# A change to a kernel

A Trainium2 kernel in Tile. Each change is traced through the code before it is run; then its result is given, and at the end why.

## The inputs

The reference program's inputs, by name, type and shape:

~~~text
x: float32 [16, 1024, 64]
adj: float32 [16, 1024, 1024]
nodemask: bool [16, 1024]
L0_gnn_W1: float32 [64, 128]
L0_gnn_b1: float32 [128]
L0_gnn_W2: float32 [128, 64]
L0_gnn_b2: float32 [64]
L2_gnn_W_qkv: float32 [1536, 64]
L2_gnn_W_proj: float32 [64, 512]
L2_gnn_b_proj: float32 [64]
L2_gnn_W_gamma: float32 [2, 64]
L2_gnn_b_gamma: float32 [2]
L3_gnn_weight: float32 [64, 64]
L3_gnn_bias: float32 [64]
~~~

## The kernel

This version passes the check below.

~~~python
from contextlib import ExitStack
import concourse.bass as bass
import concourse.tile as tile
from concourse import mybir
from concourse._compat import with_exitstack
from concourse.masks import make_identity
F32 = mybir.dt.float32
BF = mybir.dt.bfloat16
HP = mybir.dt.float16
I32 = mybir.dt.int32
I16 = mybir.dt.int16
U8 = mybir.dt.uint8
AF = mybir.ActivationFunctionType
OP = mybir.AluOpType
AX = mybir.AxisListType
PSUM = bass.MemoryType.PSUM
DRAM = bass.MemoryType.DRAM
P = 128
EPS = 1e-5
T_THRESH = 10
TAUW = (0.25, 0.5, 0.25)
NQ = 6
NBK = 64
BKW = 16
KHI = 65536.0
TOP = 2.0 ** 23
MID = 1600.0
LOW = 2048.0
@with_exitstack
def tile_preln_adj_stack(
    ctx: ExitStack,
    tc: tile.TileContext,
    x: bass.AP,
    adj: bass.AP,
    nodemask: bass.AP,
    W1: bass.AP,
    b1: bass.AP,
    W2: bass.AP,
    b2: bass.AP,
    WqkvT: bass.AP,
    WprojT: bass.AP,
    b_proj: bass.AP,
    WgT: bass.AP,
    b_gamma: bass.AP,
    W3: bass.AP,
    b3: bass.AP,
    out: bass.AP,
):
    nc = tc.nc
    B, N, D = x.shape
    C = N // P
    H = 8
    HD = W1.shape[1]
    NH = N // 512
    NG = D // 8
    SCALE = float(D) ** -0.5
    const = ctx.enter_context(tc.tile_pool(name="const", bufs=1))
    dram = ctx.enter_context(tc.tile_pool(name="dram", bufs=2, space=DRAM))
    ps = ctx.enter_context(tc.tile_pool(name="ps", bufs=1, space=PSUM))
    def a4(name, shape=(P, N), dt=F32):
        return sb.tile(list(shape), dt, tag="a4", bufs=5, name=name)
    def tb(name, shape, dt):
        return sb.tile(list(shape), dt, tag="tb", bufs=6, name=name)
    def a2(name, shape=(P, 512), dt=F32):
        return sb.tile(list(shape), dt, tag="a2", bufs=4, name=name)
    def pa(name, shape=(P, 512), dt=F32):
        return ps.tile(list(shape), dt, tag="pa", bufs=4, name=name)
    def b4(name, shape=(P, N), dt=F32):
        return sb.tile(list(shape), dt, tag="b4", bufs=2, name=name)
    def b2_(name, shape=(P, 512), dt=F32):
        return sb.tile(list(shape), dt, tag="b2", bufs=3, name=name)
    def pb(name, shape=(P, 512), dt=F32):
        return ps.tile(list(shape), dt, tag="pb", bufs=2, name=name)
    def small(name, shape, dt=F32, bufs=3):
        return sb.tile(list(shape), dt, tag="s_" + name, bufs=bufs, name=name)
    scr = ctx.enter_context(ExitStack())
    scrp = scr.enter_context(tc.tile_pool(name="scr", bufs=1))
    def sc(name, shape=(P, P), dt=F32):
        return scrp.tile(list(shape), dt, name=name)
    scr_i = sc("scr_i", (P, 5, P), I32)
    scr_f = sc("scr_f", (P, 3, P))
    identf = const.tile([P, P], F32, name="identf")
    make_identity(nc, identf)
    ident = const.tile([P, P], BF, name="ident")
    nc.vector.tensor_copy(ident, identf)
    identh = const.tile([P, P], HP, name="identh")
    nc.vector.tensor_copy(identh, identf)
    rev_i = sc("rev_i", (P, N), I32)
    nc.gpsimd.iota(rev_i, pattern=[[1, N]], base=0, channel_multiplier=0)
    rev_a = sc("rev_a", (P, N), I32)
    rev_b = sc("rev_b", (P, N), I32)
    nc.vector.memset(rev_a, 0)
    for b_ in range(N.bit_length() - 1):
        up = N.bit_length() - 2 - 2 * b_
        nc.vector.tensor_scalar(
            rev_b, rev_i, 1 << b_, abs(up), op0=OP.bitwise_and,
            op1=OP.logical_shift_left if up >= 0 else OP.logical_shift_right,
        )
        nc.vector.tensor_tensor(rev_a, rev_a, rev_b, OP.bitwise_or)
    rev = sc("rev", (P, N), HP)
    nc.vector.tensor_copy(rev, rev_a)
    rev_d = dram.tile([P, N], HP, name="rev_d")
    nc.sync.dma_start(rev_d, rev)
    not_i = const.tile([P, P], BF, name="not_i")
    nc.vector.tensor_scalar(not_i, identf, -1.0, 1.0, op0=OP.mult, op1=OP.add)
    fmp_i = scr_i[:, 0, :]
    nc.gpsimd.iota(fmp_i, pattern=[[1, P]], base=0, channel_multiplier=-1)
    fmp = scr_f[:, 0, :]
    nc.vector.tensor_copy(fmp, fmp_i)
    dif_k = const.tile([P, P], BF, name="dif_k")
    nc.vector.scalar_tensor_tensor(dif_k, fmp, 2.0, identf, op0=OP.is_equal, op1=OP.subtract)
    nc.vector.tensor_scalar(dif_k, dif_k, KHI, None, op0=OP.mult)
    nc.vector.memset(dif_k[:, 0:2], 0.0)
    less_h = const.tile([P, P], HP, name="less_h")
    nc.vector.tensor_scalar(less_h, identf, -LOW, None, op0=OP.mult)
    prow_i = scr_i[:, 1, :]
    nc.gpsimd.iota(prow_i, pattern=[[0, P]], base=0, channel_multiplier=1)
    fcol_i = scr_i[:, 2, :]
    nc.gpsimd.iota(fcol_i, pattern=[[1, P]], base=0, channel_multiplier=0)
    par_i = scr_i[:, 3, :]
    sel_w = const.tile([P, 2, 2 * BKW], HP, name="sel_w")
    nc.vector.tensor_scalar(par_i, prow_i, 1, None, op0=OP.bitwise_and)
    par = const.tile([P, 2], F32, name="par")
    nc.vector.tensor_copy(par[:, 1:2], par_i[:, 0:1])
    nc.vector.tensor_scalar(par[:, 0:1], par[:, 1:2], -1.0, 1.0, op0=OP.mult, op1=OP.add)
    for c2 in range(2):
        cols = slice(c2 * BKW, (c2 + 1) * BKW)
        for i, w in enumerate((1.0, LOW)):
            nc.vector.tensor_scalar(
                sel_w[:, i, cols], fcol_i[:, :BKW], 0.0, w, op0=OP.mult, op1=OP.add
            )
            nc.vector.tensor_scalar(sel_w[:, i, cols], sel_w[:, i, cols], par[:, c2 : c2 + 1], None, op0=OP.mult)
    def bits_reversed(x, bits, n, name):
        r, u = sc(name + "_r", (P, n), I32), sc(name + "_u", (P, n), I32)
        nc.vector.memset(r, 0)
        for i in range(bits):
            up = bits - 1 - 2 * i
            nc.vector.tensor_scalar(
                u, x, 1 << i, abs(up), op0=OP.bitwise_and,
                op1=OP.logical_shift_left if up >= 0 else OP.logical_shift_right,
            )
            nc.vector.tensor_tensor(r, r, u, OP.bitwise_or)
        return r
    pblk = scr_i[:, 3, :]
    same = scr_f[:, 1, :]
    fblk = scr_i[:, 4, :]
    nc.vector.tensor_scalar(fblk, fcol_i, 4, None, op0=OP.logical_shift_right)
    fpl = sc("fpl", (P, P), I32)
    nc.vector.tensor_scalar(fpl, fcol_i, 15, None, op0=OP.bitwise_and)
    fplr = bits_reversed(fpl, 4, P, "fpl")
    ppl = sc("ppl", (P, P), I32)
    nc.vector.tensor_scalar(ppl, prow_i, 15, None, op0=OP.bitwise_and)
    pplr = bits_reversed(ppl, 4, P, "ppl")
    nc.vector.tensor_scalar(pblk, prow_i, 4, None, op0=OP.logical_shift_right)
    nc.vector.tensor_tensor(same, pblk, fblk, OP.is_equal)
    to30 = const.tile([P, 1], I32, name="to30")
    nc.vector.tensor_scalar(to30, pplr[:, 0:1], -1.0, 30.0, op0=OP.mult, op1=OP.add)
    tri = scr_f[:, 2, :]
    nc.vector.tensor_tensor(tri, pplr, fplr, OP.is_le)
    nc.vector.tensor_tensor(tri, tri, same, OP.mult)
    nc.vector.tensor_scalar(tri, tri, 0.5, None, op0=OP.mult)
    nth = const.tile([P, P], BF, name="nth")
    nc.vector.scalar_tensor_tensor(nth, identf, -32.0, tri, op0=OP.mult, op1=OP.add)
    less_k = const.tile([P, P], BF, name="less_k")
    nc.vector.tensor_scalar(less_k, identf, -1.0 / KHI, None, op0=OP.mult)
    sel_t = const.tile([P, 2, 32], F32, name="sel_t")
    nc.vector.memset(sel_t, 0.0)
    for i in range(2):
        nc.vector.tensor_tensor(sel_t[:, i, 8 * i : 8 * i + 8], pblk[:, 0:8], fcol_i[:, 0:8], OP.is_equal)
    sel_c = const.tile([P, 2 * (D - 8) + 8], F32, name="sel_c")
    nc.vector.memset(sel_c, 0.0)
    nc.vector.tensor_scalar(pblk, prow_i, 7, None, op0=OP.bitwise_and)
    nc.vector.tensor_tensor(sel_c[:, D - 8 : D], pblk[:, 0:8], fcol_i[:, 0:8], OP.is_equal)
    tab_d = const.tile([P, 2, P], F32, name="tab_d")
    fbk = sc("fbk", (P, P), I32)
    nc.vector.tensor_scalar(fbk, fcol_i, 1, None, op0=OP.logical_shift_right)
    pbk = sc("pbk", (P, P), I32)
    nc.vector.tensor_scalar(pbk, prow_i, 63, None, op0=OP.bitwise_and)
    pbkr = bits_reversed(pbk, 6, P, "pbk")
    for e in range(2):
        nc.vector.tensor_tensor(tab_d[:, e, :], fbk, pbkr, OP.is_equal)
    nc.vector.tensor_scalar(pbkr, pbkr, 1.0, None, op0=OP.add)
    fnx = sc("fnx", (P, P))
    nc.vector.tensor_tensor(fnx, fbk, pbkr, OP.is_equal)
    nc.vector.tensor_scalar(pbk, prow_i, 6, None, op0=OP.logical_shift_right)
    for e in range(2):
        nc.vector.tensor_tensor(tab_d[:, e, :], tab_d[:, e, :], fnx, OP.subtract)
        ph_ = sc("ph_", (P, P))
        nc.vector.tensor_scalar(ph_, pbk, float(e), None, op0=OP.is_equal)
        nc.vector.tensor_tensor(tab_d[:, e, :], tab_d[:, e, :], ph_, OP.mult)
    ident2 = const.tile([P, D], F32, name="ident2")
    nc.vector.tensor_tensor(ident2, identf[:, :D], identf[:, D:], OP.add)
    ones = const.tile([P, P], BF, name="ones")
    nc.vector.memset(ones, 1.0)
    iota_b = const.tile([P, NBK, 2], BF, name="iota_b")
    nc.vector.tensor_copy(iota_b.rearrange("p b s -> p (b s)"), fbk)
    one_i = const.tile([P, 1], I32, name="one_i")
    nc.vector.memset(one_i, 1)
    mid_c = const.tile([P, 3], F32, name="mid_c")
    nc.vector.memset(mid_c[:, 0:1], MID)
    nc.vector.memset(mid_c[:, 1:2], MID * LOW)
    nc.vector.memset(mid_c[:, 2:3], -MID)
    sel_q = const.tile([P, NQ, 2 * BKW], BF, name="sel_q")
    for q in range(NQ):
        nc.vector.tensor_scalar(
            sel_q[:, q, :], prow_i[:, : 2 * BKW], float(q), KHI, op0=OP.is_equal, op1=OP.mult
        )
    nc.vector.memset(sel_q[32:33], TOP)
    q_half = const.tile([P, 2], I32, name="q_half")
    nc.vector.tensor_scalar(q_half[:, 0:1], prow_i[:, 0:1], 1, None, op0=OP.logical_shift_right)
    nc.vector.tensor_scalar(q_half[:, 1:2], prow_i[:, 0:1], 1, None, op0=OP.bitwise_and)
    q_tau = const.tile([P, 1], F32, name="q_tau")
    nc.vector.tensor_scalar(q_tau, q_half[:, 0:1], 1.0, None, op0=OP.add)
    q_add = const.tile([P, 1], F32, name="q_add")
    nc.vector.tensor_scalar(q_add, q_half[:, 1:2], 3.0, None, op0=OP.mult)
    nc.vector.memset(q_tau[32:33], 0.0)
    nc.vector.memset(q_add[32:33], 4.0)
    r_tau = const.tile([P, 1], F32, name="r_tau")
    w_one = const.tile([P, 1], F32, name="w_one")
    w_frac = const.tile([P, 1], F32, name="w_frac")
    rq_i = const.tile([P, 3], I32, name="rq_i")
    rq_f = const.tile([P, 3], F32, name="rq_f")
    nc.vector.tensor_scalar(rq_i[:, 0:1], prow_i[:, 0:1], 5, None, op0=OP.logical_shift_right)
    nc.vector.tensor_scalar(
        rq_i[:, 1:2], prow_i[:, 0:1], 3, 3, op0=OP.logical_shift_right, op1=OP.bitwise_and
    )
    nc.vector.tensor_scalar(rq_f[:, 0:1], rq_i[:, 1:2], 4.0, rq_i[:, 0:1], op0=OP.mult, op1=OP.add)
    nc.vector.memset(r_tau, 0.0)
    nc.vector.memset(w_one, 0.0)
    nc.vector.memset(w_frac, 0.0)
    for q in range(NQ):
        wt = TAUW[q // 2]
        for dst, val in (
            (r_tau, q // 2 + 1.0), (w_one, (1 - q % 2) * wt), (w_frac, (2 * (q % 2) - 1) * wt / 4)
        ):
            nc.vector.tensor_scalar(
                rq_f[:, 1:2], rq_f[:, 0:1], float(q), val, op0=OP.is_equal, op1=OP.mult
            )
            nc.vector.tensor_tensor(dst, dst, rq_f[:, 1:2], OP.add)
    at = const.tile([P, C, NBK + 1, 2], BF, name="at")
    nc.vector.memset(at, 0.0)
    w1 = const.tile([P, HD], F32, name="w1")
    for s in range(2):
        nc.sync.dma_start(w1[s * D : (s + 1) * D, :], W1)
    w2 = const.tile([HD, D], F32, name="w2")
    nc.sync.dma_start(w2, W2)
    b1c = const.tile([HD, 1], F32, name="b1c")
    nc.sync.dma_start(b1c, b1.rearrange("(h o) -> h o", o=1))
    wqkv = const.tile([P, 3 * H * D], F32, name="wqkv")
    nc.sync.dma_start(wqkv[:D, :], WqkvT)
    nc.sync.dma_start(wqkv[D:, : H * D], WqkvT[:, : H * D])
    wproj = const.tile([P, 4, 2, D], F32, name="wproj")
    nc.vector.memset(wproj, 0.0)
    for e in range(2):
        rows = slice(e * D, (e + 1) * D)
        nc.sync.dma_start(
            wproj[rows, :, e, :], WprojT.rearrange("(k p) o -> p k o", p=P)[rows]
        )
    wg = const.tile([D, 2], F32, name="wg")
    nc.sync.dma_start(wg, WgT)
    w3 = const.tile([D, D], F32, name="w3")
    nc.sync.dma_start(w3, W3)
    def row(src, n, name):
        t = const.tile([P, n], F32, name=name)
        nc.sync.dma_start(t, src.rearrange("(o n) -> o n", o=1).to_broadcast([P, n]))
        return t
    b2r = row(b2, D, "b2r")
    bpr = row(b_proj, D, "bpr")
    bgr = row(b_gamma, 2, "bgr")
    b3r = row(b3, D, "b3r")
    scr.close()
    sb = ctx.enter_context(tc.tile_pool(name="sb", bufs=1))
    mk_u = a2("mk_u", (B * C, P), U8)
    nc.sync.dma_start(mk_u, nodemask.rearrange("b (c p) -> (b c) p", p=P))
    mk_f = a2("mk_f", (B * C, P))
    nc.vector.tensor_scalar(mk_f, mk_u, 0.0, None, op0=OP.not_equal)
    mk_p = pa("mk_p", (P, B * C))
    nc.tensor.transpose(mk_p, mk_f, identf[: B * C, : B * C])
    mask = const.tile([P, B * C], F32, name="mask")
    nc.vector.tensor_copy(mask, mk_p)
    def bc(ap, shape):
        return ap.to_broadcast(list(shape))
    def act(out_, in_, func=AF.Copy, **kw):
        nc.scalar.activation(out_, in_, func, **kw)
    def norm_relu(xr, h, t2):
        sh = [P, C, D]
        mean = small("mean", [P, C])
        nc.vector.tensor_reduce(mean, xr, AX.X, OP.add)
        nc.vector.tensor_scalar(mean, mean, 1.0 / D, None, op0=OP.mult)
        d = t2("d", (P, C, D))
        nc.vector.tensor_tensor(d, xr, bc(mean[:, :, None], sh), OP.subtract)
        sq = t2("sq", (P, C, D))
        act(sq, d, AF.Square)
        ve = small("ve", [P, C])
        nc.vector.tensor_reduce(ve, sq, AX.X, OP.add)
        nc.vector.tensor_scalar(ve, ve, 1.0 / D, EPS, op0=OP.mult, op1=OP.add)
        sd = small("sd", [P, C])
        act(sd, ve, AF.Sqrt)
        r = small("r", [P, C])
        nc.vector.reciprocal(r, sd)
        e = small("e", [P, C])
        nc.vector.tensor_tensor(e, r, r, OP.mult)
        nc.vector.tensor_tensor(e, e, ve, OP.mult)
        nc.vector.tensor_scalar(e, e, -0.5, 1.5, op0=OP.mult, op1=OP.add)
        nc.vector.tensor_tensor(r, r, e, OP.mult)
        nc.vector.scalar_tensor_tensor(h, d, 0.0, bc(r[:, :, None], sh), op0=OP.max, op1=OP.mult)
    def to_cols(h, hT, rows):
        n = h.shape[2]
        for s in range(NH):
            pt = pb("pt", (n, 4, P))
            for c in range(4):
                nc.tensor.transpose(pt[:, c, :], h[:, 4 * s + c, :], identf)
            nc.scalar.copy(hT[rows, s * 512 : (s + 1) * 512], pt[rows].rearrange("d c p -> d (c p)"))
    def chunk_cols(ad, name):
        aT = sb.tile([P, C, P], F32, tag="bt", bufs=2, name=name)
        for s in range(2):
            pt = pb("pcols", (P, 4, P))
            for c in range(4):
                j = 4 * s + c
                nc.tensor.transpose(pt[:, c, :], ad[:, j * P : (j + 1) * P], identf)
            nc.scalar.copy(aT[:, 4 * s : 4 * s + 4, :], pt)
        return aT
    def adj_rows(b, c):
        ad = sb.tile([P, N], F32, tag="adj", bufs=3, name="ad")
        nc.sync.dma_start(ad, adj[b, c * P : (c + 1) * P, :])
        return ad
    def dilate(b):
        rems = [tb("rem", (P, 2, N), BF) for _ in range(C // 2)]
        valid = sb.tile([P, C, N], BF, tag="valid", bufs=1, name="valid")
        for c in range(C):
            blk = slice(c * P, (c + 1) * P)
            nb = sb.tile([P, N], BF, tag="cw", bufs=9, name="nb")
            nc.vector.tensor_scalar(nb, adj_rows(b, c), 0.0, None, op0=OP.is_gt)
            nc.vector.tensor_tensor(nb[:, blk], nb[:, blk], not_i, OP.mult)
            cum = sb.tile([P, N], HP, tag="cw", bufs=9, name="cumn")
            nc.vector.tensor_tensor_scan(cum, nb, nb, 0.0, OP.add, OP.max)
            m = cum[:, N - 1 : N]
            do = small("do", [P, 1])
            nc.vector.tensor_scalar(
                do, m, float(T_THRESH), mask[:, b * C + c : b * C + c + 1], op0=OP.is_gt, op1=OP.mult
            )
            mi = small("mi", [P, 1], I32)
            nc.vector.tensor_scalar(mi, m, 1.0, None, op0=OP.add)
            nc.vector.tensor_scalar(mi, mi, 1, None, op0=OP.logical_shift_right)
            sk = small("sk", [P, 3])
            nc.vector.tensor_scalar(sk[:, 0:1], mi, 1.0, do, op0=OP.add, op1=OP.mult)
            nc.vector.tensor_scalar(sk[:, 1:2], sk[:, 0:1], -1.5, 1.5, op0=OP.mult, op1=OP.add)
            nc.vector.tensor_scalar(sk[:, 2:3], sk[:, 0:1], 0.5, -0.5, op0=OP.mult, op1=OP.add)
            act(cum, cum, AF.Abs, bias=sk[:, 1:2])
            rem = rems[c // 2][:, c % 2, :]
            nc.vector.tensor_scalar(rem, cum, sk[:, 2:3], None, op0=OP.is_equal)
            nc.vector.tensor_tensor(rem, rem, nb, OP.mult)
            nc.vector.tensor_tensor(nb, nb, rem, OP.subtract)
            nc.vector.tensor_tensor(nb[:, blk], nb[:, blk], ident, OP.add)
            pt = pa("pv", (P, C, P), BF)
            for j in range(C):
                nc.tensor.transpose(pt[:, j, :], nb[:, j * P : (j + 1) * P], ident)
            nc.scalar.copy(valid[:, :, blk], pt)
            yield 8.0
        for j in range(C):
            nc.vector.tensor_tensor(valid[:, j, :], valid[:, j, :], rems[j // 2][:, j % 2, :], OP.is_gt)
        yield valid
    def ranks(V):
        L = N.bit_length() - 1
        F = V
        steps = []
        for l in range(L):
            for k in range(l, -1, -1):
                steps.append((l, k))
        half = N // 2
        def sides(X, l, k):
            st = 1 << (L - 1 - k)
            v = X.rearrange("p (u two s) -> p u two s", two=2, s=st)
            lo, hi = v[:, :, 0, :], v[:, :, 1, :]
            return lo, (hi[:, ::-1, :] if k == l else hi), hi
        def like(X, k):
            return X.rearrange("p (u s) -> p u s", s=1 << (L - 1 - k))
        md = dram.tile([(len(steps) + 1) // 2, P, 2, half], HP, name="md")
        for n, (l, k) in enumerate(steps):
            G = sb.tile([P, N], F32, tag="a4", bufs=5, name="sv")
            lo, hi, _ = sides(F, l, k)
            olo, _, ohi = sides(G, l, k)
            if n % 2 == 0:
                m = sb.tile([P, 2, half], HP, tag="cw", bufs=9, name="sm")
            nc.vector.tensor_tensor(like(m[:, n % 2, :], k), lo, hi, OP.is_gt)
            nc.vector.tensor_tensor(olo, lo, hi, OP.min)
            nc.vector.tensor_tensor(ohi, lo, hi, OP.max)
            if n % 2 == 1 or n == len(steps) - 1:
                nc.sync.dma_start(md[n // 2, :, : n % 2 + 1, :], m[:, : n % 2 + 1, :])
            F = G
            yield 1.6
        vs = dram.tile([P, N], F32, name="vs_d")
        nc.sync.dma_start(vs, F)
        R = sb.tile([P, N], HP, tag="v", bufs=8, name="rev")
        nc.sync.dma_start(R, rev_d)
        last = (len(steps) - 1) // 2
        def fetch(i):
            m = sb.tile([P, 2, half], HP, tag="cw", bufs=9, name="sb")
            w = min(2, len(steps) - 2 * i)
            nc.sync.dma_start(m[:, :w, :], md[i, :, :w, :])
            return m
        back = [fetch(i) for i in range(last, last - 3, -1)]
        for n in range(len(steps) - 1, -1, -1):
            l, k = steps[n]
            if n % 2 == 1 or n == len(steps) - 1:
                m = back.pop(0)
                if n // 2 >= 3:
                    back.append(fetch(n // 2 - 3))
            G = sb.tile([P, N], HP, tag="v", bufs=8, name="sr")
            lo, _, hi = sides(R, l, k)
            olo, ohi, _ = sides(G, l, k)
            d = sb.tile([P, half], HP, tag="d1", bufs=2, name="sd")
            nc.vector.tensor_tensor(like(d, k), hi, lo, OP.subtract)
            nc.vector.tensor_tensor(d, d, m[:, n % 2, :], OP.mult)
            nc.vector.tensor_tensor(olo, lo, like(d, k), OP.add)
            nc.vector.tensor_tensor(ohi, hi, like(d, k), OP.subtract)
            R = G
            yield 1.6
        pt = pa("pr", (P, C, P), HP)
        for j in range(C):
            nc.tensor.transpose(pt[:, j, :], R[:, j * P : (j + 1) * P], identh)
        rs = a2("rs", (P, C, P), HP)
        nc.scalar.copy(rs, pt)
        rk = dram.tile([P, C, P], HP, name="rk_d")
        nc.sync.dma_start(rk, rs)
        yield rk, vs
    def places(rk):
        ri = a2("ri", (P, C, D), I32)
        nc.vector.tensor_copy(ri, rk)
        bi = a2("bi", (P, C, D), I32)
        nc.vector.tensor_scalar(bi, ri, 4, None, op0=OP.logical_shift_right)
        bk = sb.tile([P, C, D], BF, tag="bk", bufs=1, name="bk")
        nc.vector.tensor_copy(bk, bi)
        ti = a2("ti", (P, C, D), I32)
        nc.vector.tensor_scalar(ti, ri, 15, None, op0=OP.bitwise_and)
        tj = a2("tj", (P, C, D), I32)
        nc.vector.tensor_tensor(tj, bc(one_i[:, :, None], [P, C, D]), ti, OP.logical_shift_left)
        pw = sb.tile([P, C, D], BF, tag="pw", bufs=1, name="pw")
        nc.vector.tensor_copy(pw, tj)
        return bk, pw
    def positions(valid):
        m1 = a4("m1", dt=I16)
        for t in range(NH):
            pm = pa("pm")
            for j in range(C):
                nc.tensor.matmul(
                    pm, ones, valid[:, j, t * 512 : (t + 1) * 512], start=j == 0, stop=j == C - 1
                )
            nc.vector.tensor_scalar(m1[:, t * 512 : (t + 1) * 512], pm, -1.0, None, op0=OP.add)
        krow = sb.tile([P, NQ, N], HP, tag="krow", bufs=1, name="krow")
        for ti in range(3):
            for up in range(2):
                n = a4("n", dt=I16)
                nc.vector.tensor_scalar(n, m1, ti + 1.0, 3.0 * up, op0=OP.mult, op1=OP.add)
                nc.vector.tensor_scalar(n, n, 2, None, op0=OP.logical_shift_right)
                nc.scalar.copy(krow[:, 2 * ti + up, :], n)
        n6 = a4("n6", dt=I16)
        nc.vector.tensor_scalar(n6, m1, q_tau, q_add, op0=OP.mult, op1=OP.add)
        nc.vector.tensor_scalar(n6, n6, 2, None, op0=OP.logical_shift_right)
        kq = sb.tile([P, N], HP, tag="kq", bufs=1, name="kq")
        nc.scalar.copy(kq, n6)
        nr = a4("nr", dt=I16)
        nc.vector.tensor_scalar(nr, m1, r_tau, None, op0=OP.mult)
        nc.vector.tensor_scalar(nr, nr, 3, None, op0=OP.bitwise_and)
        coef = sb.tile([P, N], BF, tag="coef", bufs=1, name="coef")
        nc.vector.tensor_scalar(coef, nr, w_frac, w_one, op0=OP.mult, op1=OP.add)
        return krow, kq, coef
    def sorted_table(s, vs):
        rows = slice(s * D, (s + 1) * D)
        u = a4("u", (P, 8, D))
        pt = pa("put", (P, 8, D))
        for q in range(8):
            nc.tensor.transpose(pt[:, q, :], vs[rows, q * P : (q + 1) * P], identf[rows, rows])
        nc.scalar.copy(u, pt)
        df = a4("df", (P, D // 2, 2, 8, 2))
        for e in range(2):
            pd = pa("pd", (P, 8, D // 2, 2))
            nc.tensor.matmul(pd, tab_d[:, e, :], u, start=True, stop=True)
            for c2 in range(2):
                nc.vector.tensor_scalar(
                    df[:, :, c2, :, e], pd[:, :, :, c2].rearrange("p q c -> p c q"),
                    par[:, c2 : c2 + 1], None, op0=OP.mult,
                )
        tab = sb.tile([P, 3, D // 2, 2 * BKW], BF, tag="tab", bufs=1, name="tab")
        df = df.rearrange("p c s q e -> p (c s q e)")
        for i in range(3):
            part = tab[:, i].rearrange("p c k -> p (c k)")
            nc.vector.tensor_copy(part, df)
            if i < 2:
                nc.vector.tensor_tensor(df, df, part, OP.subtract)
        return tab
    def pair_weights(c0, bk, pw):
        sh = [P, C, NBK, 2]
        ib = bc(iota_b[:, None, :, :], sh)
        b_ = bc(bk[:, :, None, c0 : c0 + 2], sh)
        cw = sb.tile(sh, BF, tag="cw", bufs=9, name="cw")
        nc.vector.tensor_tensor(cw, ib, b_, OP.is_gt)
        eq = a2("eq", sh, BF)
        nc.vector.tensor_tensor(eq, ib, b_, OP.is_equal)
        nc.vector.tensor_tensor(at[:, :, 1:, :], eq, bc(pw[:, :, None, c0 : c0 + 2], sh), OP.mult)
        dw = sb.tile(sh, BF, tag="cw", bufs=9, name="dw")
        nc.vector.tensor_tensor(dw, at[:, :, 1:, :], at[:, :, :NBK, :], OP.subtract)
        return cw, dw
    def group(g, t, bk, pw, valid, weights):
        hs = slice(t * 512, (t + 1) * 512)
        cum = tb("cum", (P, 4, 512), HP)
        c1 = tb("c1", (P, 4, 512), HP)
        c0 = tb("c0", (P, 4, 512), HP)
        yield cum, c1, c0
        def low_part(pp, pw_, hi):
            nc.tensor.matmul(pw_, less_h, hi, start=False, stop=True, skip_group_check=True)
            act(c0[:, pp, :], pw_, AF.Identity, bias=mid_c[:, 1:2])
        late = None
        for pp in range(4):
            if t == 0:
                weights[pp] = pair_weights(8 * g + 2 * pp, bk, pw)
            cw, dw = (w.rearrange("p c b s -> p c (b s)") for w in weights[pp])
            pc = pa("pc")
            for j in range(C):
                nc.tensor.matmul(pc, cw[:, j, :], valid[:, j, hs], start=j == 0, stop=j == C - 1)
            nc.scalar.copy(cum[:, pp, :], pc)
            if late is not None:
                low_part(*late)
            pw_ = pa("pword")
            for j in range(C):
                nc.tensor.matmul(pw_, dw[:, j, :], valid[:, j, hs], start=j == 0, stop=False, skip_group_check=True)
            nc.tensor.matmul(pw_, dif_k, cum[:, pp, :], start=False, stop=False, skip_group_check=True)
            hi = sb.tile([P, 512], HP, tag="d1", bufs=2, name="hi")
            act(hi, pw_, AF.Identity, bias=mid_c[:, 0:1], scale=1.0 / LOW)
            act(c1[:, pp, :], hi, AF.Identity, bias=mid_c[:, 2:3])
            late = (pp, pw_, hi)
            yield None
        low_part(*late)
        yield None
    def picks(bk, pw, valid, tab, krow, kq, coef, z):
        weights = {}
        steps = [(g, t, q) for g in range(NG) for t in range(NH) for q in range(NQ)]
        tables = {}
        def make(g, t):
            gen = group(g, t, bk, pw, valid, weights)
            tables[g, t] = next(gen)
            return gen
        coming = make(0, 0)
        for _ in coming:
            yield 4.0
        coming = iter(())
        state = {}
        vs_of = {}
        def compare(n):
            g, t, q = steps[n]
            hs = slice(t * 512, (t + 1) * 512)
            cum, c1, c0 = tables[g, t]
            le = a4("le", (P, 4, 512), HP)
            nc.vector.tensor_tensor(
                le, cum, bc(krow[:, q : q + 1, hs], [P, 4, 512]), OP.is_le
            )
            wb = a4("wb", (P, 4, 512), HP)
            nc.vector.tensor_tensor(wb, le, c1, OP.mult)
            wa = a4("wa", (P, 4, 512), HP)
            nc.vector.tensor_tensor(wa, le, c0, OP.mult)
            val = pa("val")
            for i in range(3):
                for pp in range(4):
                    nc.tensor.matmul(
                        val[32 * pp : 32 * pp + 32, :], tab[:, i, 4 * g + pp, :], le[:, pp, :],
                        start=i == 0, stop=i == 2, tile_position=(0, 32 * pp),
                    )
            vs = sb.tile([P, 512], F32, tag="v", bufs=8, name="vs")
            nc.scalar.copy(vs, val)
            prep = pa("prep")
            for i in range(3):
                for pp in range(4):
                    w, r = (
                        (sel_q[:, q, :], kq[:, hs]), (sel_w[:, 1, :], wb[:, pp, :]),
                        (sel_w[:, 0, :], wa[:, pp, :]),
                    )[i]
                    nc.tensor.matmul(
                        prep[32 * pp : 32 * pp + 32, :], w, r, start=i == 0, stop=i == 2,
                        tile_position=(0, 32 * pp),
                    )
            wi = a2("wi")
            nc.scalar.copy(wi, prep)
            state[n] = [wi, vs]
        def bits(n):
            wi, vs = state[n]
            bit = a2("bit", dt=I32)
            nc.vector.tensor_scalar(
                bit, wi.bitcast(I32), to30, 0x40000000, op0=OP.logical_shift_left, op1=OP.bitwise_and
            )
            pz = pa("pz")
            up = lambda x: x.bitcast(BF).rearrange("p (n two) -> p n two", two=2)[:, :, 1]
            nc.tensor.matmul(pz, nth, up(bit), start=True, stop=False)
            nc.tensor.matmul(pz, less_k, up(wi), start=False, stop=True)
            state[n] = [pz, vs]
        def value(n):
            g, t, q = steps[n]
            pz, vs = state.pop(n)
            nc.vector.scalar_tensor_tensor(vs, pz, -191.0, vs, op0=OP.is_equal, op1=OP.mult)
            vs_of[q] = vs
            if q == NQ - 1:
                agg = pa("agg")
                for q_ in range(NQ):
                    h, i = divmod(q_, 4)
                    nc.tensor.matmul(
                        agg[32 * i : 32 * i + 32, :], sel_t[:, h, :], vs_of.pop(q_),
                        start=h == 0, stop=h == 1 or i > 1, tile_position=(0, 32 * i),
                        skip_group_check=True,
                    )
            if q == NQ - 1:
                hs = slice(t * 512, (t + 1) * 512)
                w = a2("w")
                nc.vector.tensor_tensor(w, agg, coef[:, hs], OP.mult)
                half = slice(t * D, (t + 1) * D)
                acc = pa("acc")
                nc.tensor.matmul(
                    acc[half, :], sel_c[:, D - 8 - 8 * g : 2 * D - 8 - 8 * g], w,
                    start=True, stop=True, tile_position=(0, t * D), skip_group_check=True,
                )
                if g == 0:
                    nc.vector.tensor_copy(z[half, t, :], acc[half, :])
                else:
                    nc.vector.tensor_tensor(z[half, t, :], z[half, t, :], acc[half, :], OP.add)
        last = len(steps)
        for n in range(last + 2):
            if n < last:
                compare(n)
                if steps[n][2] == 0 and n + NQ < last:
                    coming = make(*steps[n + NQ][:2])
            if 0 <= n - 1 < last:
                bits(n - 1)
            next(coming, None)
            if 0 <= n - 2:
                value(n - 2)
            yield 6.0
    def ranked(b):
        h = a4("h0", (P, C, 2, D))
        for s in range(2):
            xr = a2("x0", (P, C, D))
            nc.sync.dma_start(xr, x[b + s].rearrange("(c p) d -> p c d", p=P))
            norm_relu(xr, h[:, :, s, :], a2)
        V = a4("sv0")
        for s in range(NH):
            pt = pa("pt0", (P, 4, P))
            for c in range(4):
                nc.tensor.transpose(
                    pt[:, c, :], h[:, 4 * s + c].rearrange("p s d -> p (s d)"), identf
                )
            nc.scalar.copy(V[:, s * 512 : (s + 1) * 512], pt.rearrange("d c p -> d (c p)"))
        hd = dram.tile([P, N], F32, name="h_d")
        nc.sync.dma_start(hd, V)
        yield 10.0
        for r in ranks(V):
            if isinstance(r, float):
                yield r
        yield (hd,) + r
    def layer0(b, h_d, rk_d, vs_d):
        s = b % 2
        rows = slice(s * D, (s + 1) * D)
        for valid in dilate(b):
            if isinstance(valid, float):
                yield valid
        z = sb.tile([P, NH, 512], F32, tag="hT", bufs=1, name="z")
        for t in range(NH):
            nc.sync.dma_start(
                z[(1 - t) * D : (2 - t) * D, t, :], h_d[rows, t * 512 : (t + 1) * 512]
            )
        rk = a2("rk", (P, C, D), HP)
        nc.sync.dma_start(rk, rk_d[:, :, rows])
        vs = a4("vs")
        nc.sync.dma_start(vs[rows, :], vs_d[rows, :])
        bk, pw = places(rk)
        tab = sorted_table(s, vs)
        yield 10.0
        where = positions(valid)
        yield 10.0
        yield from picks(bk, pw, valid, tab, *where, z)
        xr = sb.tile([P, C, D], F32, tag="xr", bufs=2, name="xr")
        nc.sync.dma_start(xr, x[b].rearrange("(c p) d -> p c d", p=P))
        y = pa("y0", (P, C, D))
        for t in range(NH):
            ph = pa("ph", (HD, 512))
            nc.tensor.matmul(ph, w1, z[:, t, :], start=True, stop=True)
            hid = a2("hid", (HD, 512))
            act(hid, ph, AF.Relu, bias=b1c)
            for c in range(4):
                nc.tensor.matmul(
                    y[:, 4 * t + c, :], hid[:, c * P : (c + 1) * P], w2, start=True, stop=True
                )
        o = a2("o0", (P, C, D))
        nc.vector.tensor_tensor(o, y, bc(b2r[:, None, :], [P, C, D]), OP.add)
        nc.vector.tensor_tensor(o, o, bc(mask[:, b * C : (b + 1) * C, None], [P, C, D]), OP.mult)
        nc.vector.tensor_tensor(xr, xr, o, OP.add)
        yield xr
    def weighted(aT, h):
        two = pb("two", (P, P))
        for j in range(C):
            lo = j % 2 * D
            nc.tensor.matmul(
                two[lo : lo + D, :], h[:, j, :], aT[:, j, :], start=j < 2, stop=j >= C - 2,
                tile_position=(0, lo), skip_group_check=True,
            )
        part = small("aoT", [P, P], bufs=2)
        nc.scalar.copy(part, two)
        po = pb("po", (P, D))
        nc.tensor.matmul(po, part, ident2, start=True, stop=True)
        return po
    def layer1(b, xr, adjT_d):
        h = b2_("h1", (P, C, D))
        norm_relu(xr, h, b2_)
        yield 0.5
        for i in range(C):
            ad = adj_rows(b, i)
            rc = small("rc1", [P, 1], bufs=2)
            act(ad, ad, AF.Copy, accum_out=rc)
            nc.vector.tensor_scalar(rc, rc, 1.0, None, op0=OP.add)
            nc.vector.reciprocal(rc, rc)
            aT = chunk_cols(ad, "aT1")
            nc.sync.dma_start(adjT_d[i], aT)
            po = weighted(aT, h)
            o = small("o1", [P, D], bufs=2)
            nc.vector.tensor_tensor(o, po, h[:, i, :], OP.add)
            nc.vector.tensor_scalar(o, o, rc, None, op0=OP.mult)
            ok = small("ok1", [P, D], I32, bufs=2)
            nc.vector.tensor_tensor(ok, o, o, OP.is_equal)
            z = small("z1", [P, D], bufs=1)
            nc.gpsimd.memset(z, 0.0)
            nc.vector.copy_predicated(z, ok, o)
            nc.vector.tensor_tensor(xr[:, i, :], xr[:, i, :], z, OP.add)
            yield 0.3
    def layer2(b, xr):
        h = b4("h2", (P, C, 2, D))
        norm_relu(xr, h[:, :, 0, :], b2_)
        hT = sb.tile([P, N], F32, tag="hT2", bufs=1, name="h2T")
        to_cols(h[:, :, 0, :], hT, slice(0, D))
        pg = pb("pg", (P, C, 2))
        for j in range(C):
            nc.tensor.matmul(pg[:, j, :], hT[:D, j * P : (j + 1) * P], wg, start=True, stop=True)
        gm = small("gm", [P, C, 2])
        nc.vector.tensor_tensor(gm, pg, bc(bgr[:, None, :], [P, C, 2]), OP.add)
        act(gm, gm, AF.Exp)
        g0 = small("g0", [P, C])
        nc.vector.tensor_scalar(g0, gm[:, :, 0], SCALE, None, op0=OP.mult)
        nc.vector.tensor_tensor(h[:, :, 1, :], h[:, :, 0, :], bc(g0[:, :, None], [P, C, D]), OP.mult)
        to_cols(h.rearrange("p c s d -> p c (s d)"), hT, slice(D, P))
        nc.vector.tensor_tensor(xr, xr, bc(bpr[:, None, :], [P, C, D]), OP.add)
        yield 0.7
        HW = H * D
        for pr in range(H // 2):
            kT = sb.tile([P, N], F32, tag="kT", bufs=1, name="kT")
            qT = sb.tile([P, N], F32, tag="qT", bufs=1, name="qT")
            v = sb.tile([P, C, P], F32, tag="v2", bufs=1, name="v2")
            for dst, rows, c0 in ((kT, slice(0, D), HW), (qT, slice(D, P), 0)):
                for t in range(NH):
                    hs = slice(t * 512, (t + 1) * 512)
                    pk = pb("pk")
                    nc.tensor.matmul(
                        pk, wqkv[rows, c0 + pr * P : c0 + (pr + 1) * P], hT[rows, hs],
                        start=True, stop=True,
                    )
                    nc.scalar.copy(dst[:, hs], pk)
            for t in range(NH):
                pv = pb("pv2", (P, 4, P))
                for c in range(4):
                    j = 4 * t + c
                    nc.tensor.matmul(
                        pv[:, c, :], hT[:D, j * P : (j + 1) * P],
                        wqkv[:D, 2 * HW + pr * P : 2 * HW + (pr + 1) * P], start=True, stop=True,
                    )
                nc.scalar.copy(v[:, 4 * t : 4 * t + 4, :], pv)
            yield 0.5
            for i in range(C):
                ad = adj_rows(b, i)
                act(ad, ad, AF.Copy, scale=gm[:, i, 1:2])
                sums = small("sums", [P, 2])
                eTs = []
                ss = [b4("s") for _ in range(2)]
                nms = [None, None]
                for t in range(NH):
                    hs = slice(t * 512, (t + 1) * 512)
                    sps = ps.tile([P, 2, 512], F32, tag="sp", bufs=1, name="sp")
                    for e in range(2):
                        lo = e * D
                        nc.tensor.matmul(
                            sps[:, e, :], qT[lo : lo + D, i * P : (i + 1) * P], kT[lo : lo + D, hs],
                            start=True, stop=True,
                        )
                    for e in range(2):
                        nm = small("nm", [P, 1], bufs=6)
                        nc.vector.tensor_tensor_reduce(
                            ss[e][:, hs], sps[:, e, :], ad[:, hs], -1.0, 3.0e38 if t == 0 else nms[e],
                            op0=OP.add, op1=OP.min, accum_out=nm,
                        )
                        nms[e] = nm
                for e in range(2):
                    act(ss[e], ss[e], AF.Exp, bias=nms[e], scale=-1.0, accum_out=sums[:, e : e + 1])
                    eTs.append(chunk_cols(ss[e], "eT"))
                ao = pb("ao", (P, P))
                for j in range(C):
                    for e in range(2):
                        lo = e * D
                        nc.tensor.matmul(
                            ao[lo : lo + D, :], v[:, j, lo : lo + D], eTs[e][:, j, :],
                            start=j == 0, stop=j == C - 1, tile_position=(0, lo), skip_group_check=True,
                        )
                rs = small("rs", [P, 2])
                nc.vector.reciprocal(rs, sums)
                aT = small("aoT", [P, P], bufs=2)
                nc.scalar.copy(aT, ao)
                pp = pb("pp", (P, 2, D))
                nc.tensor.matmul(pp, aT, wproj[:, pr], start=True, stop=True)
                for e in range(2):
                    nc.vector.scalar_tensor_tensor(
                        xr[:, i, :], pp[:, e, :], rs[:, e : e + 1], xr[:, i, :], op0=OP.mult, op1=OP.add
                    )
                yield 1.0
    def layer3(b, xr, adjT_d):
        h = b2_("h3", (P, C, D))
        norm_relu(xr, h, b2_)
        hT = sb.tile([P, N], F32, tag="hT2", bufs=1, name="h3T")
        to_cols(h, hT, slice(0, D))
        ph = pb("ph3", (P, C, D))
        for j in range(C):
            nc.tensor.matmul(ph[:, j, :], hT[:D, j * P : (j + 1) * P], w3, start=True, stop=True)
        hid = b2_("hid3", (P, C, D))
        nc.scalar.copy(hid, ph)
        nc.vector.tensor_tensor(xr, xr, bc(b3r[:, None, :], [P, C, D]), OP.add)
        yield 0.5
        for i in range(C):
            aT = sb.tile([P, C, P], F32, tag="bt", bufs=2, name="aT3")
            nc.sync.dma_start(aT, adjT_d[i])
            po = weighted(aT, hid)
            nc.vector.tensor_tensor(xr[:, i, :], xr[:, i, :], po, OP.add)
            yield 0.3
        nc.sync.dma_start(out[b].rearrange("(c p) d -> p c d", p=P), xr)
    done, pairs = {}, {}
    def first(b):
        if b % 2 == 0:
            for r in ranked(b):
                if isinstance(r, float):
                    yield r
            pairs[b // 2] = r
        for r in layer0(b, *pairs[b // 2]):
            if isinstance(r, float):
                yield r
        done[b] = r
    def rest(b):
        xr = done.pop(b)
        adjT_d = dram.tile([C, P, C, P], F32, name="adjT_d")
        yield from layer1(b, xr, adjT_d)
        yield from layer2(b, xr)
        yield from layer3(b, xr, adjT_d)
    def together(one, one_all, two, two_all):
        at_, whole = [0.0, 0.0], (one_all, two_all)
        live = [one, two]
        while live[0] is not None or live[1] is not None:
            i = 0 if live[1] is None or (live[0] is not None and at_[0] <= at_[1]) else 1
            r = next(live[i], None)
            if r is None:
                live[i] = None
            else:
                at_[i] += r / whole[i]
    for b in range(B + 1):
        together(
            first(b) if b < B else iter(()), 880.0 if b % 2 == 0 else 700.0,
            rest(b - 1) if b else iter(()), 41.0,
        )
_INS = [
    "x", "adj", "nodemask", "L0_gnn_W1", "L0_gnn_b1", "L0_gnn_W2", "L0_gnn_b2", "L2_gnn_W_qkv",
    "L2_gnn_W_proj", "L2_gnn_b_proj", "L2_gnn_W_gamma", "L2_gnn_b_gamma", "L3_gnn_weight", "L3_gnn_bias",
]
_TRANSPOSED = ("L2_gnn_W_qkv", "L2_gnn_W_proj", "L2_gnn_W_gamma")
def kernel(**inputs):
    import numpy as _np
    import concourse.bacc as _bacc
    import concourse.tile as _tile
    from concourse import mybir as _mybir
    from concourse.bass_utils import run_bass_kernel_spmd as _run
    nc = _bacc.Bacc("TRN2", target_bir_lowering=False, num_devices=1)
    arrays, args = {}, []
    for name in _INS:
        a = _np.asarray(inputs[name])
        if name in _TRANSPOSED:
            a = a.T
        a = _np.ascontiguousarray(a)
        if a.dtype == _np.bool_:
            a = a.view(_np.uint8)
        arrays[f"in_{name}_dram"] = a
        args.append(nc.dram_tensor(f"in_{name}_dram", a.shape, _mybir.dt.from_np(a.dtype), kind="ExternalInput").ap())
    shape = tuple(inputs["x"].shape)
    args.append(nc.dram_tensor("out_0_dram", shape, _mybir.dt.float32, kind="ExternalOutput").ap())
    with _tile.TileContext(nc) as tc:
        tile_preln_adj_stack(tc, *args)
    r = _run(nc, [arrays], core_ids=[0])
    return r.results[0]["out_0_dram"]
~~~

## The check

Each version is built for the chip and then run in the instruction-level simulator with its race detector on. The run must end, and the outputs must be finite and agree with the reference within bounds. A version can fail by a data race, a semaphore race, a deadlock, NaN or inf, wrong values, a read of memory that it has not written, or a refusal by the build. The simulator fills memory that was never written with NaN and refuses most reads of bytes that still belong to an earlier tile. Tile gives a tile its slot at its first write; tiles of one tag take their slots in the order in which the code first writes them, while other ready work may be reordered; a deadlock over slots is found when the kernel is built. The race detector takes semaphore waits and drains, with what follows from them, as order. Queue order serves between TensorE's matmuls and transposes, except in the row-tile case below; on another engine it does not order a compute instruction's write after an earlier compute instruction's read, whatever the distance. It also counts as data races, when nothing orders them, two engines on one PSUM bank and 32-partition quadrant, reads included; two matmuls from different row tiles of one tiling mode into one bank and quadrant; and two Pool instructions in which different Q7 cores both read or both write the same 16 partitions, the cores being counted from each operand's start partition. A wait on an engine's compute instruction covers its earlier compute instructions. Most reads of SBUF or PSUM bytes last written under another tensor's name are refused, padding included.

## Change 1, to the kernel above

~~~diff
--- before.py
+++ after.py
@@ -64,7 +64,9 @@
     def a2(name, shape=(P, 512), dt=F32):
         return sb.tile(list(shape), dt, tag="a2", bufs=4, name=name)
     def pa(name, shape=(P, 512), dt=F32):
-        return ps.tile(list(shape), dt, tag="pa", bufs=4, name=name)
+        return ps.tile(list(shape), dt, tag="pa", bufs=2, name=name)
+    def pc_(name, shape=(P, 512), dt=F32):
+        return ps.tile(list(shape), dt, tag="pc", bufs=2, name=name)
     def b4(name, shape=(P, N), dt=F32):
         return sb.tile(list(shape), dt, tag="b4", bufs=2, name=name)
     def b2_(name, shape=(P, 512), dt=F32):
@@ -282,6 +284,11 @@
         return ap.to_broadcast(list(shape))
     def act(out_, in_, func=AF.Copy, **kw):
         nc.scalar.activation(out_, in_, func, **kw)
+    def adjoining(made):
+        first = next(made)
+        with tc.issue_after(first.ins), tc.high_priority():
+            for _ in made:
+                pass
     def norm_relu(xr, h, t2):
         sh = [P, C, D]
         mean = small("mean", [P, C])
@@ -315,9 +322,10 @@
         aT = sb.tile([P, C, P], F32, tag="bt", bufs=2, name=name)
         for s in range(2):
             pt = pb("pcols", (P, 4, P))
-            for c in range(4):
-                j = 4 * s + c
-                nc.tensor.transpose(pt[:, c, :], ad[:, j * P : (j + 1) * P], identf)
+            adjoining(
+                nc.tensor.transpose(pt[:, c, :], ad[:, (4 * s + c) * P : (4 * s + c + 1) * P], identf)
+                for c in range(4)
+            )
             nc.scalar.copy(aT[:, 4 * s : 4 * s + 4, :], pt)
         return aT
     def adj_rows(b, c):
@@ -515,15 +523,21 @@
             if t == 0:
                 weights[pp] = pair_weights(8 * g + 2 * pp, bk, pw)
             cw, dw = (w.rearrange("p c b s -> p c (b s)") for w in weights[pp])
-            pc = pa("pc")
-            for j in range(C):
+            pc = pc_("pc")
+            adjoining(
                 nc.tensor.matmul(pc, cw[:, j, :], valid[:, j, hs], start=j == 0, stop=j == C - 1)
+                for j in range(C)
+            )
             nc.scalar.copy(cum[:, pp, :], pc)
             if late is not None:
                 low_part(*late)
-            pw_ = pa("pword")
-            for j in range(C):
-                nc.tensor.matmul(pw_, dw[:, j, :], valid[:, j, hs], start=j == 0, stop=False, skip_group_check=True)
+            pw_ = pc_("pword")
+            adjoining(
+                nc.tensor.matmul(
+                    pw_, dw[:, j, :], valid[:, j, hs], start=j == 0, stop=False, skip_group_check=True
+                )
+                for j in range(C)
+            )
             nc.tensor.matmul(pw_, dif_k, cum[:, pp, :], start=False, stop=False, skip_group_check=True)
             hi = sb.tile([P, 512], HP, tag="d1", bufs=2, name="hi")
             act(hi, pw_, AF.Identity, bias=mid_c[:, 0:1], scale=1.0 / LOW)
@@ -554,32 +568,30 @@
             nc.vector.tensor_tensor(
                 le, cum, bc(krow[:, q : q + 1, hs], [P, 4, 512]), OP.is_le
             )
+            wa = a4("wa", (P, 4, 512), HP)
+            nc.vector.tensor_tensor(wa, le, c0, OP.mult)
             wb = a4("wb", (P, 4, 512), HP)
             nc.vector.tensor_tensor(wb, le, c1, OP.mult)
-            wa = a4("wa", (P, 4, 512), HP)
-            nc.vector.tensor_tensor(wa, le, c0, OP.mult)
-            val = pa("val")
-            for i in range(3):
-                for pp in range(4):
-                    nc.tensor.matmul(
-                        val[32 * pp : 32 * pp + 32, :], tab[:, i, 4 * g + pp, :], le[:, pp, :],
-                        start=i == 0, stop=i == 2, tile_position=(0, 32 * pp),
-                    )
+            prep, val = pa("prep"), pa("val")
+            rounds = [
+                (prep, [sel_w[:, 1, :]] * 4, [wb[:, pp, :] for pp in range(4)]),
+                (prep, [sel_q[:, q, :]] * 4, [kq[:, hs]] * 4),
+                (prep, [sel_w[:, 0, :]] * 4, [wa[:, pp, :] for pp in range(4)]),
+            ] + [
+                (val, [tab[:, i, 4 * g + pp, :] for pp in range(4)], [le[:, pp, :] for pp in range(4)])
+                for i in range(3)
+            ]
+            adjoining(
+                nc.tensor.matmul(
+                    dst[32 * pp : 32 * pp + 32, :], w[pp], r[pp], start=i % 3 == 0, stop=i % 3 == 2,
+                    tile_position=(0, 32 * pp),
+                )
+                for i, (dst, w, r) in enumerate(rounds) for pp in range(4)
+            )
+            wi = a2("wi")
+            nc.scalar.copy(wi, prep)
             vs = sb.tile([P, 512], F32, tag="v", bufs=8, name="vs")
             nc.scalar.copy(vs, val)
-            prep = pa("prep")
-            for i in range(3):
-                for pp in range(4):
-                    w, r = (
-                        (sel_q[:, q, :], kq[:, hs]), (sel_w[:, 1, :], wb[:, pp, :]),
-                        (sel_w[:, 0, :], wa[:, pp, :]),
-                    )[i]
-                    nc.tensor.matmul(
-                        prep[32 * pp : 32 * pp + 32, :], w, r, start=i == 0, stop=i == 2,
-                        tile_position=(0, 32 * pp),
-                    )
-            wi = a2("wi")
-            nc.scalar.copy(wi, prep)
             state[n] = [wi, vs]
         def bits(n):
             wi, vs = state[n]
@@ -599,13 +611,14 @@
             vs_of[q] = vs
             if q == NQ - 1:
                 agg = pa("agg")
-                for q_ in range(NQ):
-                    h, i = divmod(q_, 4)
+                adjoining(
                     nc.tensor.matmul(
-                        agg[32 * i : 32 * i + 32, :], sel_t[:, h, :], vs_of.pop(q_),
-                        start=h == 0, stop=h == 1 or i > 1, tile_position=(0, 32 * i),
+                        agg[32 * (q_ % 4) : 32 * (q_ % 4) + 32, :], sel_t[:, q_ // 4, :], vs_of[q_],
+                        start=q_ < 4, stop=q_ > 1, tile_position=(0, 32 * (q_ % 4)),
                         skip_group_check=True,
                     )
+                    for q_ in range(NQ)
+                )
             if q == NQ - 1:
                 hs = slice(t * 512, (t + 1) * 512)
                 w = a2("w")
@@ -693,12 +706,13 @@
         yield xr
     def weighted(aT, h):
         two = pb("two", (P, P))
-        for j in range(C):
-            lo = j % 2 * D
+        adjoining(
             nc.tensor.matmul(
-                two[lo : lo + D, :], h[:, j, :], aT[:, j, :], start=j < 2, stop=j >= C - 2,
-                tile_position=(0, lo), skip_group_check=True,
-            )
+                two[j % 2 * D : j % 2 * D + D, :], h[:, j, :], aT[:, j, :], start=j < 2,
+                stop=j >= C - 2, tile_position=(0, j % 2 * D), skip_group_check=True,
+            )
+            for j in range(C)
+        )
         part = small("aoT", [P, P], bufs=2)
         nc.scalar.copy(part, two)
         po = pb("po", (P, D))
@@ -778,12 +792,13 @@
                 for t in range(NH):
                     hs = slice(t * 512, (t + 1) * 512)
                     sps = ps.tile([P, 2, 512], F32, tag="sp", bufs=1, name="sp")
-                    for e in range(2):
-                        lo = e * D
+                    adjoining(
                         nc.tensor.matmul(
-                            sps[:, e, :], qT[lo : lo + D, i * P : (i + 1) * P], kT[lo : lo + D, hs],
-                            start=True, stop=True,
+                            sps[:, e, :], qT[e * D : (e + 1) * D, i * P : (i + 1) * P],
+                            kT[e * D : (e + 1) * D, hs], start=True, stop=True,
                         )
+                        for e in range(2)
+                    )
                     for e in range(2):
                         nm = small("nm", [P, 1], bufs=6)
                         nc.vector.tensor_tensor_reduce(
@@ -795,13 +810,13 @@
                     act(ss[e], ss[e], AF.Exp, bias=nms[e], scale=-1.0, accum_out=sums[:, e : e + 1])
                     eTs.append(chunk_cols(ss[e], "eT"))
                 ao = pb("ao", (P, P))
-                for j in range(C):
-                    for e in range(2):
-                        lo = e * D
-                        nc.tensor.matmul(
-                            ao[lo : lo + D, :], v[:, j, lo : lo + D], eTs[e][:, j, :],
-                            start=j == 0, stop=j == C - 1, tile_position=(0, lo), skip_group_check=True,
-                        )
+                adjoining(
+                    nc.tensor.matmul(
+                        ao[e * D : (e + 1) * D, :], v[:, j, e * D : (e + 1) * D], eTs[e][:, j, :],
+                        start=j == 0, stop=j == C - 1, tile_position=(0, e * D), skip_group_check=True,
+                    )
+                    for j in range(C) for e in range(2)
+                )
                 rs = small("rs", [P, 2])
                 nc.vector.reciprocal(rs, sums)
                 aT = small("aoT", [P, P], bufs=2)
~~~

### Trace

1. Hunks in order.
- `pa` goes from `bufs=4` to `bufs=2`; a new helper `pc_` has PSUM tag `pc`, `bufs=2`.
- New `adjoining`: takes the first instruction from a generator, traces the rest under `tc.issue_after(first.ins)` and `tc.high_priority()`.
- `chunk_cols`: four transposes through `adjoining`, tag `pb`.
- `group`: `pc` and `pword` move to tag `pc`, their eight matmuls through `adjoining`.
- `compare`: `wa` before `wb` (tag `a4`); `prep` before `val` (tag `pa`); prep rounds now wb, kq, wa; `wi` is copied before `vs`.
- `value`: the `agg` matmuls through `adjoining`, `vs_of[q_]` in place of `pop`.
- `weighted`, `sps`, `ao`: same matmuls, through `adjoining`.

2. PSUM space. Each `pa` shape is at most 2 KiB per partition: `pv` 8·128·2 = 2048, `put` 8·64·4 = 2048, `pd` 8·32·2·4 = 2048, `y0` 8·64·4 = 2048. Banks: `pa` 2, `pc` 2, `pb` 2, `sp` 2·512·4 = 4096 bytes = 2. The sum is 8, and the Trainium skill's PSUM page gives 8 banks per partition. It fits exactly, as 4+2+2 did before.

3. Do two `pa` slots suffice for the pipeline in `picks`? First-write order at a middle trip n+1: prep(n+1), val(n+1), pz(n); before it prep(n), val(n), pz(n-1). When prep(n+1) comes, val(n) is free after `nc.scalar.copy(vs, val)`, while pz(n-1) still holds a slot. prep(n+1) takes the first. val(n+1) needs prep(n+1) or pz(n-1) released. The only reader of pz(n-1) is `scalar_tensor_tensor(vs, pz, -191.0, vs, ...)` in value(n-1), later in the text. Does that reader depend on val(n+1)? It needs pz(n-1) and vs(n-1), writes in place and asks for no slot. It is ready work on VectorE and may go ahead of later-blocked work. Then pz(n) takes the slot of prep(n+1) once `wi` is copied. No cycle.

4. Can the `wi` copy itself be blocked? Tag `a2` has 4 slots, order wi(n), bit(n-1), wi(n+1), bit(n). wi(n) lives until `matmul(pz, less_k, up(wi))` of bits(n); bit(n-1) ends with pz(n-1), whose `pa` turn is before prep(n+1). wi(n+1) therefore finds a slot, with `eq` and `w` short-lived in between. `eq` is consumed by the `at` product, which needs no pa tile. Closed.

5. The end of a group, step m with q = 5, traced at trip m+2. Order in `pa`: prep(m+2), val(m+2), pz(m+1), agg, acc. pz(m+1) takes one slot, agg the one of val(m+2), which requires `vs(m+2)` in tag `v`. Live `v` tiles: m-5..m (six, held for agg), m+1, m+2: eight, and `bufs=8`. So the copy completes and agg gets its slot. acc follows after `nc.vector.tensor_tensor(w, agg, ...)` frees agg; acc needs w, w needs an `a2` slot, of which wi(m+2) holds one and bit(m+1) goes with pz(m+1). prep(m+3) follows acc's read into `z`, and val(m+3) follows value(m+1). At the last trips compare stops, leaving only pz, agg, acc: looser. No cycle.

6. First and last `pa` users outside picks. In layer0 `y = pa("y0")` is named before `ph`, but is first written after `hid`: order ph0, y, ph1. ph0 slot A, y slot B, ph1 needs A, freed by `act(hid, ph, AF.Relu, ...)`. hid is in `a2`, and the first hid does not wait on ph1. Two suffice. `put`, `pd`, `pm`, `pv`, `pr`, `pt0` are each evacuated by a copy that needs no further pa tile.

7. Tag `pc`: order pc0, pw0, pc1, pw1, pc2. pc1 takes the slot of pc0 after the cum copy. pw1 needs pc1 or pw0 freed; pc1 goes after its copy. pc2 needs pw0 freed, which needs `low_part` of pw0: a matmul into pw0 itself and an act to `c0`. `c0` is in `tb`, six slots, three per group; group G+1 needs the slots of G-1, last read in compare(G-1, q=5), traced earlier. `hi` has two slots and hi(0) ends with that low_part. Closed.

8. Does `adjoining` create a backwards edge? The edges run from later matmuls to the first, NoSync, on TensorE. For `ao` the first reads `eTs[0]` and `v`; the e=1 matmul needs the transposes of `eTs[1]`, traced before and carrying edges only to their own first. The raised priority affects ready instructions and leaves dependencies standing. In `compare` the first is the wb round into prep; val's first write is inside the block but later in tag order. The `pb` order pcols×4, ao, pp is unchanged, and only `rest` uses `pb`. The body of `high_priority` is not printed; it enters only as an ordering preference.

9. Python binding: `adjoining` drains the generator at once, so `pp`, `j`, `hs`, `dst` have current values. `rounds` holds six entries; `i % 3 == 0` gives start at i=0 (prep) and i=3 (val), stop at 2 and 5. Twelve matmuls each, four quadrants each. `agg`: start for q_ 0..3; q_ 4, 5 accumulate in quadrants 0, 1; stop `q_ > 1` equals the old `h == 1 or i > 1`. Without `pop`, do the vs tiles stay held? `weights` also keeps old cw and dw while replacements are written: 8 kept plus 2 new against nine `cw` slots. That passes, so a Python reference is not what holds a slot.

10. The new summation order in prep. Old: kq, wb, wa; new: wb, kq, wa. `dif_k` yields KHI·(cum[b-1]-cum[b]), at least -16·65536 = -2^20, so c1 is an integer near -512 or above. The wb round gives multiples of 2048 up to about 2^26 in magnitude: 2^15 units, exact in fp32. Adding TOP + KHI·k, also a multiple of 2048 and under 2^26, is exact. wa, the small integers, still comes last, when the sum is back near 2^23. Both orders give the same bits. `start` now falls on the wb round in each quadrant, and the PSUM page says that flag clears only the bank's written quadrants, so the four column tiles do not disturb one another.

11. PSUM conflicts. prep and val are separate tiles, hence separate banks; the copy of prep may overlap matmuls into val legally. The tile_position rows are all 0 in prep, val, agg, two and ao. `sps` uses row tiles 0 and 64 but writes `sps[:, e, :]`, one bank each. Accumulation groups open together (pword, prep, two) lie in different banks. Slot reuse after a reader carries Tile's waits.

12. SBUF: no tag grows. The `wa`/`wb` swap keeps three `a4` tiles per compare out of five; both are read by prep, le by prep's products and val, and none needs the next step's tiles. Operand types, partitions and engines are as before.

13. Weighing. The riskiest new access is the first write of val(n+1) with only two `pa` slots while pz(n-1) is held. It is closed by `nc.vector.scalar_tensor_tensor(vs, pz, -191.0, vs, ...)`, which depends on nothing that waits for val(n+1). The remaining doubt is how the scheduler treats raised priority with slots this tight. The forecast is that it passes.

Verdict before the run: it passes the check (chance of passing: 85 in 100).

### Result

The version passed the check. It also gave the right result on a Trainium2 chip.

## Why change 1 passed

A near version produced NaN or inf:

~~~text
NonfiniteError: kT_8221 has 67 nan elements, 0.2044677734375%
~~~

From that version to this one (the hunks that bear on the fault; 10 others are left out):

~~~diff
--- before.py
+++ after.py
@@ -782,10 +793,11 @@
                     hs = slice(t * 512, (t + 1) * 512)
                     sps = ps.tile([P, 2, 512], F32, tag="sp", bufs=1, name="sp")
-                    for e in range(2):
-                        lo = e * D
+                    adjoining(
                         nc.tensor.matmul(
-                            sps[:, e, :], *((qT[lo : lo + D, i * P : (i + 1) * P], kT[lo : lo + D, hs]) if e == 0 else (qT[lo : lo + D, i * P : (i + 1) * P].bitcast(BF)[:, :P], kT[lo : lo + D, hs].bitcast(BF)[:, :512])),
-                            start=True, stop=True,
+                            sps[:, e, :], qT[e * D : (e + 1) * D, i * P : (i + 1) * P],
+                            kT[e * D : (e + 1) * D, hs], start=True, stop=True,
                         )
+                        for e in range(2)
+                    )
                     for e in range(2):
                         nm = small("nm", [P, 1], bufs=6)
~~~

The tightest place is tag `pa`, cut to `bufs=2`. In trip n+1 of `picks`, `val` needs a free bank, and one may still be held by the `pz` of step n-1. Its reader, `nc.vector.scalar_tensor_tensor(vs, pz, -191.0, vs, ...)`, writes in place and waits on nothing from trip n+1, so the bank comes free. Tag `pc` turns over through `nc.scalar.copy(cum[:, pp, :], pc)` and `low_part`. PSUM is exactly full: 2+2+2+2 = 8 banks, the count on the Trainium skill's PSUM page.

The near version failed on something else, in the score matmul. For `e == 1` it read `kT[lo : lo + D, hs].bitcast(BF)[:, :512]` and a bitcast `qT`. The tile is F32, so every second bf16 element is the low half of a float's mantissa, and such bits can spell NaN. The message fits: 64 rows by 512 columns is 32768 elements, and 67 of them is 0.2044677734375%. About 16384 are low halves, and an all-ones 8-bit exponent is expected in about 64 of those. The rule comes from the code: `bitcast` reinterprets bytes and does not convert. This version passes `kT[e * D : (e + 1) * D, hs]` as F32 for both values of `e`. The near run shows nothing about `adjoining`.

The trace in hindsight. The forecast was right. Step 3 decided it, with steps 5 and 7 carrying the slot argument through agg, acc and tag `pc`. Recounted: 8 PSUM banks; eight `v` tiles at the end of a group against `bufs=8`; multiples of 2048 up to 2^26, hence 2^15 units; twelve matmuls each into `prep` and `val`. Step 8 rested on the unprinted bodies of `tc.high_priority` and the scheduler, and step 13 kept that as its doubt. The build and run settle it for this kernel. Steps 11 and 12 cover the near version's place only in brief: step 11 gives the row tiles and banks of `sps`, and step 12 says that operand types are as before.

To carry over. When matmul loops are rewritten as generators and PSUM slots are split, trace who frees each slot before the next first write. Also compare each operand's dtype view, since a `bitcast` of an F32 tile to BF that does not skip the low halves feeds raw mantissa halves to the matmul.
